# Compressed interaction network over gathered embeddings, with a three-layer dense head

A Trainium2 kernel in raw Bass, and a series of changes to it. Each change is traced through the code, then its result is given.

The kernel handles 512 samples as four chunks of 128, and each chunk as sixteen tiles of eight samples by sixteen embedding positions. Pool gathers embedding rows into `rows1`, multiplies some feature pairs and folds second-layer sums; ACT copies rows and drains PSUM; DVE multiplies the other pairs and accumulates; PE runs the transposes and matmuls; SP issues the DMAs that build `factor` and the shifted `pairs`. While the tiles of chunk `c` run, the `EVENTS` table places the last layers of chunk `c - 1` and the preparation of chunk `c + 1` between them. The two `aux` PSUM banks are shared through numbered uses: `aux_full` counts fills, and `aux_drained` counts releases per bank. All order between engines comes from explicit semaphores, some of which start with a `sem_inc` that stands for free slots.

## The inputs

The reference program's inputs, by name, type and shape:

~~~text
dense_ctx: float32 [512, 16]
ids: int32 [512, 39]
tbl_0: float32 [1000, 16]
tbl_1: float32 [1000, 16]
tbl_2: float32 [1250, 16]
tbl_3: float32 [1000, 16]
tbl_4: float32 [1250, 16]
tbl_5: float32 [12500, 16]
tbl_6: float32 [12500, 16]
tbl_7: float32 [1250, 16]
tbl_8: float32 [125000, 16]
tbl_9: float32 [1000, 16]
tbl_10: float32 [125000, 16]
tbl_11: float32 [12500, 16]
tbl_12: float32 [12500, 16]
tbl_13: float32 [125000, 16]
tbl_14: float32 [1250, 16]
tbl_15: float32 [1000, 16]
tbl_16: float32 [125000, 16]
tbl_17: float32 [1250, 16]
tbl_18: float32 [12500, 16]
tbl_19: float32 [1250, 16]
tbl_20: float32 [125000, 16]
tbl_21: float32 [1000, 16]
tbl_22: float32 [12500, 16]
tbl_23: float32 [125000, 16]
tbl_24: float32 [1000, 16]
tbl_25: float32 [1000, 16]
tbl_26: float32 [12500, 16]
tbl_27: float32 [12500, 16]
tbl_28: float32 [1250, 16]
tbl_29: float32 [12500, 16]
tbl_30: float32 [12500, 16]
tbl_31: float32 [12500, 16]
tbl_32: float32 [125000, 16]
tbl_33: float32 [12500, 16]
tbl_34: float32 [1250, 16]
tbl_35: float32 [125000, 16]
tbl_36: float32 [1000, 16]
tbl_37: float32 [1250, 16]
tbl_38: float32 [12500, 16]
W_top1: float32 [400, 512]
b_top1: float32 [512]
W_top2: float32 [512, 256]
b_top2: float32 [256]
W_top3: float32 [256, 1]
L0_rec_f0: float32 [1521, 128]
L0_rec_f1: float32 [4992, 128]
L0_rec_f2: float32 [4992, 128]
~~~

## The kernel

This version passes the check below.

~~~python
import concourse.bass as bass
from concourse import mybir
from contextlib import ExitStack
B, F0, D, M = 512, 39, 16, 128
CH = 128
NCH = B // CH
TB = 128 // D
TPC = CH // TB
POS = CH * D
FP = F0 + 1
NS = (F0 + 1) // 2
SPT = 3
NK = -(-NS // SPT)
PAIR_ROWS = [F0 * len(range(k, NS, NK)) for k in range(NK)]
FACTOR_START = [-NK * j % F0 for j in range(SPT)]
PER = SPT * F0 + NK - 1
LATE = 7
NG = POS // 512
GT = TPC // NG
GB = CH // NG
GROUPS = [list(range(f, min(f + 4, F0))) for f in range(0, F0, 4)]
NQ = len(GROUPS)
RING = 5
ACT_Q = [0, 2, 3, 5, 6, 8]
DVE_Q = [q for q in range(NQ) if q not in ACT_Q]
NA = len(ACT_Q)
PRODS = 3
GRAM_AFTER = 8
STEPS = [("scale", [1, 0]), ("scale", [4]), ("add", [2, 3]), ("add", [5]), ("scale", [7]),
         ("add", [6]), ("scale", [9]), ("add", [8])]
NSTEPS = len(STEPS)
def step_of(q):
    return next(i for i, (_, used) in enumerate(STEPS) if q in used)
def step_before(i):
    earlier = [n for n in range(i) if STEPS[n][0] == STEPS[i][0]]
    return earlier[-1] + 1 if earlier else 0
EVENTS = [(0, "x0P", NG - 1), (0, "x0T", 0), (0, "layer3", 0), (1, "mlp1", 0), (2, "mlp2", 0),
          (3, "mlp3", 0), (5, "layer1", 0), (6, "x0P", 0), (9, "layer1", 1), (10, "x0P", 1), (13, "layer1", 2),
          (14, "x0P", 2), (15, "layer1", 3),
          (15, "rows", 0)]
VPAIRS, VPAIRS_AFTER, PPAIRS_AFTER = 3, {1: 0, 5: 1, 9: 2, 13: 3}, {3: 0, 7: 1, 11: 2, 14: 3}
PPAIRS = NK - VPAIRS
GATHERS = [4, 4, 4, 1, 2, 5, 4, 1, 2, 5, 4, 1, 2, 0, 0, 0]
assert sum(GATHERS) == F0
TAIL = ["layer3", "mlp1", "mlp2", "mlp3"]
X0T_USES = D // 4
PROLOGUE = [("x0T", 0)] + [("x0P", g) for g in range(NG - 1)] + [("layer1", g) for g in range(NG)]
def zero(c):
    return isinstance(c, int) and c == 0
PROLOGUE_LAYER1 = D // 4 + NG - 1
def uses_of(what):
    return {"x0T": X0T_USES, "rows": 0}.get(what, 1)
def events(first, last):
    out, n = [], 0
    for tile, what, g in EVENTS:
        if (first and what in TAIL) or (last and what not in TAIL and (what, g) != ("x0P", NG - 1)):
            continue
        out.append((tile, what, g, n))
        n += uses_of(what)
    return out, n
USES = events(False, False)[1]
USES0 = sum(uses_of(what) for what, _ in PROLOGUE)
BASE = USES0 + events(True, False)[1] - USES
assert USES % 2 == 0 and BASE > 0
def layer1_use(c, g):
    if zero(c):
        return (PROLOGUE_LAYER1 + g, 0)
    n = BASE - USES + next(n for _, what, group, n in events(False, False)[0] if (what, group) == ("layer1", g))
    assert n >= 0
    return (n, c)
def bank_of(use):
    return use[0] % 2
def filled(use):
    return use[1] * USES + (use[0] + 1)
def free_before(use):
    return use[1] * (USES // 2) + use[0] // 2
def taken_out(use):
    return use[1] * (USES // 2) + (use[0] // 2 + 1)
def build(nc, t):
    fp32, fp32r, i32, u32 = mybir.dt.float32, mybir.dt.float32r, mybir.dt.int32, mybir.dt.uint32
    ALU, ACT, AX = mybir.AluOpType, mybir.ActivationFunctionType, mybir.AxisListType
    ctx = ExitStack()
    with ctx:
        def sb(name, shape, dt=fp32):
            return ctx.enter_context(nc.sbuf_tensor(name, shape, dt))
        def sem(name):
            return ctx.enter_context(nc.semaphore(name))
        row_ids = sb("row_ids", [CH, 2, F0], i32)
        rows1 = sb("rows1", [CH, F0, D])
        rows = sb("rows", [CH, PER, D])
        x0per = sb("x0per", [PER, CH, D])
        factor = sb("factor", [SPT * F0, 2, 512])
        pairs = sb("pairs", [SPT * F0, 2, NK, 512])
        x0pos = sb("x0pos", [128, TPC, FP])
        x0diag = sb("x0diag", [128, 2, GT, TB, FP])
        x1h = sb("x1h", [M, POS], fp32r)
        x1l = sb("x1l", [M, POS], fp32r)
        w1 = sb("w1", [SPT * F0, NK, M])
        w2h = sb("w2h", [M, F0, M], fp32r)
        w2l = sb("w2l", [M, F0, M], fp32r)
        w3 = sb("w3", [M, F0, M])
        prod = sb("prod", [128, PRODS, 512])
        scaled = sb("scaled", [128, 2, 512])
        added = sb("added", [128, 2, 512])
        both = sb("both", [128, 512])
        x2 = sb("x2", [128, GT, M])
        gram = sb("gram", [M, FP, CH])
        w2raw = gram[:, 0:F0, :]
        periods = rows[:, 0:SPT * F0, :].rearrange("p (j f) d -> p j f d", f=F0)
        EARLY_F, LATE_F = slice(0, F0 - LATE), slice(F0 - LATE, F0)
        w1t = prod[0:SPT * F0, 0:2, :].rearrange("p a n -> p (a n)")[:, 0:NK * M].rearrange("p (k m) -> p k m", m=M)
        sum1 = sb("sum1", [M, NCH, CH])
        sum2 = sb("sum2", [M, CH])
        s3 = sb("s3", [M, CH])
        denseT = sb("denseT", [D, B])
        wt1 = sb("wt1", [128, 3, 512])
        wt1d = sb("wt1d", [D, 512])
        bt1 = sb("bt1", [128, 4])
        wt2 = sb("wt2", [128, 4, 256])
        bt2 = sb("bt2", [128, 2])
        wt3 = sb("wt3", [128, 2])
        h1 = sb("h1", [128, 4, CH])
        h2 = sb("h2", [128, 2, CH])
        y = sb("y", [1, B])
        ident = sb("ident", [128, 128])
        rowmask = sb("rowmask", [128, TB])
        ybank = [ctx.enter_context(nc.psum_tensor(f"ybank{i}", [128, 512], fp32)) for i in range(RING)]
        aux = [ctx.enter_context(nc.psum_tensor(f"aux{i}", [128, 512], fp32)) for i in range(2)]
        gbank = ctx.enter_context(nc.psum_tensor("gbank", [128, 512], fp32))
        w1_in, w2_in, w3_in, top_in = sem("w1_in"), sem("w2_in"), sem("w3_in"), sem("top_in")
        ids_in = sem("ids_in")
        next_ids_in = sem("next_ids_in")
        early_in, late_in = sem("early_in"), sem("late_in")
        rows_copied = sem("rows_copied")
        const_step = sem("const_step")
        w1_step = sem("w1_step")
        x0per_ready = sem("x0per_ready")
        factor_in = [sem("factor_in0"), sem("factor_in1")]
        shifted_in = [[sem(f"shifted_in{p}_{k}") for k in range(NK)] for p in range(2)]
        ppairs_ready = sem("ppairs_ready")
        vpairs_ready = sem("vpairs_ready")
        x0pos_ready = sem("x0pos_ready")
        diag_ready = sem("diag_ready")
        w2h_ready, w2l_ready = sem("w2h_ready"), sem("w2l_ready")
        x1h_ready = sem("x1h_ready")
        x1_ready = sem("x1_ready")
        y_ready = sem("y_ready")
        prod_ready = sem("prod_ready")
        acc_step = sem("acc_step")
        joined = sem("joined")
        folded = sem("folded")
        x2_ready = sem("x2_ready")
        gram_ready = sem("gram_ready")
        gram_drained = sem("gram_drained")
        aux_full = sem("aux_full")
        aux_drained = [sem("aux_drained0"), sem("aux_drained1")]
        out_done = sem("out_done")
        CONSTS = 6
        block = ctx.enter_context(nc.Block())
        def multiplied(c, g, k):
            if zero(c):
                return vpairs_ready, g * NK + k + 1
            if k < VPAIRS:
                return vpairs_ready, c * (NG * VPAIRS) + (NG * (NK - VPAIRS) + g * VPAIRS + k + 1)
            return ppairs_ready, c * (NG * PPAIRS) + ((g - NG) * PPAIRS + k - VPAIRS + 1)
        def slot_count(c, g, dmas):
            return c * (NG // 2 * 16 * dmas) + (g // 2 + 1) * 16 * dmas
        @block.sync
        def _(sp):
            sp.dma_start(row_ids[:, 0, :], t["ids"][0:CH, :]).then_inc(ids_in, 16)
            sp.dma_start(w1[:], t["w1a"]).then_inc(w1_in, 16)
            sp.dma_start(w1t[:, 1:NK, :], t["w1b"][:, 1:NK, :]).then_inc(w1_in, 16)
            sp.dma_start(w1t[F0:, 0, :], t["w1b"][F0:, 0, :]).then_inc(w1_in, 16)
            sp.dma_start(row_ids[:, 1, :], t["ids"][CH:2 * CH, :]).then_inc(next_ids_in, 16)
            def shift(c, g):
                if g == 0:
                    sp.wait_ge(x0per_ready, c + 1)
                if g >= 2:
                    sp.wait_ge(aux_full, filled(layer1_use(c, g - 2)))
                elif not zero(c):
                    sp.wait_ge(x1_ready, c * NG + (g - 1))
                for j, start in enumerate(FACTOR_START):
                    sp.dma_start(factor[j * F0:(j + 1) * F0, g % 2, :],
                                 x0per[start:start + F0, g * GB:(g + 1) * GB, :].rearrange("p b d -> p (b d)")
                                 ).then_inc(factor_in[g % 2], 16)
                for k in range(1, NK):
                    sp.dma_start(pairs[0:PAIR_ROWS[k], g % 2, k, :],
                                 x0per[k:k + PAIR_ROWS[k], g * GB:(g + 1) * GB, :].rearrange("p b d -> p (b d)")
                                 ).then_inc(shifted_in[g % 2][k], 16)
            def next_ids(c):
                sp.wait_ge(rows_copied, c)
                sp.dma_start(row_ids[:, 1, :], t["ids"][bass.ds(c * CH, CH), :]).then_inc(next_ids_in, 16)
            for g in range(NG):
                shift(0, g)
            with sp.Fori(1, NCH - 1) as c:
                for g in range(NG):
                    if g == 0:
                        next_ids(c + 1)
                    shift(c, g)
            for g in range(NG):
                shift(NCH - 1, g)
            last_use = (BASE + events(False, True)[1] + len(TAIL) - 1, NCH - 1)
            sp.wait_ge(aux_drained[bank_of(last_use)], taken_out(last_use))
            sp.dma_start(t["out"].rearrange("b o -> o b"), y[:]).then_inc(out_done, 16)
            sp.wait_ge(out_done, 16)
        @block.gpsimd
        def _(pool):
            def gather(slot, features):
                for f in features:
                    nc.gpsimd.indirect_dma_start(
                        rows1[:, f, :], None, t["tables"][f],
                        bass.IndirectOffsetOnAxis(ap=row_ids[:, slot, f:f + 1].bitcast(u32), axis=0)
                        ).then_inc(early_in if f < F0 - LATE else late_in, 16)
            def multiply_pairs(c, g):
                pool.wait_ge(factor_in[g % 2], slot_count(c, g, SPT))
                for k in range(VPAIRS, NK):
                    n = PAIR_ROWS[k]
                    pool.wait_ge(shifted_in[g % 2][k], slot_count(c, g, 1))
                    nc.gpsimd.tensor_tensor(pairs[0:n, g % 2, k, :], pairs[0:n, g % 2, k, :], factor[0:n, g % 2, :],
                                            ALU.mult).then_inc(ppairs_ready, 1)
            def spread_x0(c, g):
                if not zero(c) or g >= 2:
                    pool.wait_ge(gram_ready, c * TPC + ((g - 1) * GT + TPC))
                pool.wait_ge(x0pos_ready, c * NG + (g + 1))
                for i in range(GT):
                    last = nc.gpsimd.tensor_tensor(
                        x0diag[:, g % 2, i, :, :], x0pos[:, g * GT + i, :].unsqueeze(1).broadcast_to([128, TB, FP]),
                        rowmask[:].unsqueeze(2).broadcast_to([128, TB, FP]), ALU.mult)
                last.then_inc(diag_ready, 1)
            def fold(c, tt):
                slot = tt % 2
                done = c * TPC + tt
                pool.wait_ge(acc_step, c * (TPC * NSTEPS) + (tt + 2) * NSTEPS)
                nc.gpsimd.tensor_tensor(both[:], scaled[:, slot, :], added[:, slot, :], ALU.add).then_inc(joined, 1)
                pool.wait_ge(joined, done + 3)
                nc.gpsimd.tensor_tensor(both[:, 0:256], both[:, 0:256], both[:, 256:512], ALU.add).then_inc(folded, 1)
                pool.wait_ge(folded, done + 1)
                pool.wait_ge(gram_ready, done + (TPC - GT + 1))
                nc.gpsimd.tensor_tensor(x2[:, tt % GT, :], both[:, 0:128], both[:, 128:256],
                                        ALU.add).then_inc(x2_ready, 1)
            pool.sem_inc(joined, 2)
            pool.wait_ge(ids_in, 16)
            gather(0, range(F0))
            nc.gpsimd.memset(ident[:], 0.0).then_inc(const_step, 1)
            nc.gpsimd.memset(rowmask[:], 1.0).then_inc(const_step, 1)
            nc.gpsimd.memset(x0pos[:, :, F0:FP], 1.0).then_inc(const_step, 1)
            pool.wait_ge(const_step, 3)
            nc.gpsimd.affine_select(out=ident[:], in_=ident[:], compare_op=ALU.not_equal, fill=1.0, base=0,
                                    pattern=[[-1, 128]], channel_multiplier=1).then_inc(const_step, 1)
            nc.gpsimd.affine_select(out=rowmask[:], in_=rowmask[:], compare_op=ALU.is_ge, fill=0.0, base=0,
                                    pattern=[[-D, TB]], channel_multiplier=1).then_inc(const_step, 1)
            pool.wait_ge(const_step, 5)
            nc.gpsimd.affine_select(out=rowmask[:], in_=rowmask[:], compare_op=ALU.is_ge, fill=0.0, base=D - 1,
                                    pattern=[[D, TB]], channel_multiplier=-1).then_inc(const_step, 1)
            pool.wait_ge(const_step, CONSTS)
            pool.wait_ge(next_ids_in, 16)
            pool.wait_ge(rows_copied, 1)
            gather(1, range(F0))
            spread_x0(0, 0)
            def chunk(c, gathers, last):
                for tt in range(TPC):
                    g, i = tt // GT, tt % GT
                    if tt == 0 and gathers:
                        pool.wait_ge(next_ids_in, c * 16 + 32)
                        pool.wait_ge(rows_copied, c + 2)
                    fold(c, tt)
                    if i == 0 and g + 1 < NG:
                        spread_x0(c, g + 1)
                    elif i == 0 and not last:
                        spread_x0(c + 1, 0)
                    if tt in PPAIRS_AFTER and not last:
                        multiply_pairs(c + 1, PPAIRS_AFTER[tt])
                    if gathers:
                        gather(1, range(sum(GATHERS[:tt]), sum(GATHERS[:tt + 1])))
            with pool.Fori(0, NCH - 2) as c:
                chunk(c, True, False)
            chunk(NCH - 2, False, False)
            chunk(NCH - 1, False, True)
        @block.tensor
        def _(pe):
            def take_aux(use):
                if not (zero(use[1]) and use[0] < 2):
                    pe.wait_ge(aux_drained[bank_of(use)], free_before(use))
                return aux[bank_of(use)]
            def wait_use(use):
                pe.wait_ge(aux_drained[bank_of(use)], taken_out(use))
            def x0_transposed(c, g, use):
                pe.wait_ge(rows_copied, c + 1)
                for u in range(X0T_USES):
                    bank = take_aux((use[0] + u, use[1]))
                    for j in range(4):
                        last = nc.tensor.transpose(bank[0:PER, j * CH:(j + 1) * CH],
                                                   rows[:, :, 4 * u + j], ident[:])
                    last.then_inc(aux_full, 1)
            def wait_positions(c, use):
                pe.wait_ge(x0per_ready, c + 1)
                pe.wait_ge(aux_drained[bank_of(use)], free_before(use))
            def x0_positions(c, g, use):
                for i in range(GT):
                    tt = g * GT + i
                    last = nc.tensor.transpose(
                        aux[bank_of(use)][:, i * FP:i * FP + F0],
                        x0per[0:F0, tt * TB:(tt + 1) * TB, :].rearrange("p b d -> p (b d)"), ident[0:F0, 0:F0])
                last.then_inc(aux_full, 1)
            def layer1(c, g, use):
                bank = take_aux(use)
                for k, n in enumerate(PAIR_ROWS):
                    pe.wait_ge(*multiplied(c, g, k))
                    last = nc.tensor.matmul(bank[:], w1[0:n, k, :], pairs[0:n, g % 2, k, :],
                                            start=(k == 0), stop=(k == NK - 1))
                last.then_inc(aux_full, 1)
            def gram_product(c, tt):
                g, i = tt // GT, tt % GT
                if i == 0:
                    pe.wait_ge(diag_ready, c * NG + (g + 1))
                pe.wait_ge(x2_ready, c * TPC + (tt + 1))
                pe.wait_ge(gram_drained, c * TPC + (tt + 1))
                nc.tensor.matmul(gbank[:, 0:TB * FP], x2[:, i, :],
                                 x0diag[:, g % 2, i, :, :].rearrange("p r f -> p (r f)"),
                                 start=True, stop=True).then_inc(gram_ready, 1)
            def tile(c, tt):
                if tt % GT == 0:
                    pe.wait_ge(x1_ready, c * NG + (tt // GT + 1))
                for q, feats in enumerate(GROUPS):
                    before, back = (q - RING, 1) if q >= RING else (q - RING + NQ, 0)
                    if before in ACT_Q:
                        pe.wait_ge(prod_ready, c * (TPC * NA) + ((tt + back) * NA + ACT_Q.index(before) + 1))
                    else:
                        pe.wait_ge(acc_step, c * (TPC * NSTEPS) + ((tt + back) * NSTEPS + step_of(before) + 1))
                    n = len(feats) * M
                    out = ybank[q % RING][:, 0:n]
                    pos = slice(tt * 128, (tt + 1) * 128)
                    high = w2h[:, feats[0]:feats[-1] + 1, :].rearrange("p f m -> p (f m)")
                    low = w2l[:, feats[0]:feats[-1] + 1, :].rearrange("p f m -> p (f m)")
                    nc.tensor.matmul(out, x1h[:, pos], high, start=True, stop=False)
                    nc.tensor.matmul(out, x1h[:, pos], low, start=False, stop=False)
                    nc.tensor.matmul(out, x1l[:, pos], high, start=False, stop=True).then_inc(y_ready, 1)
                    if q == GRAM_AFTER and not (zero(c) and tt == 0):
                        gram_product(c, tt - 1)
            def layer3(c, g, use):
                pe.wait_ge(gram_drained, (c + 1) * TPC + 1)
                bank = take_aux(use)
                for f in range(F0):
                    last = nc.tensor.matmul(bank[:, 0:CH], w3[:, f, :], gram[:, f, :],
                                            start=(f == 0), stop=(f == F0 - 1))
                last.then_inc(aux_full, 1)
            def mlp1(c, g, use, before):
                wait_use(before)
                bank = take_aux(use)
                for i in range(4):
                    cols = slice(i * 128, (i + 1) * 128)
                    nc.tensor.matmul(bank[:, cols], wt1[:, 1, cols], sum2[:], start=True, stop=False)
                    nc.tensor.matmul(bank[:, cols], wt1[:, 0, cols],
                                     sum1[:, bass.ds(c, 1), :].rearrange("p c b -> p (c b)"), start=False, stop=False)
                    nc.tensor.matmul(bank[:, cols], wt1[:, 2, cols], s3[:], start=False, stop=False)
                    last = nc.tensor.matmul(bank[:, cols], wt1d[:, cols], denseT[:, bass.ds(c * CH, CH)],
                                            start=False, stop=True)
                last.then_inc(aux_full, 1)
            def mlp2(c, g, use, before):
                wait_use(before)
                bank = take_aux(use)
                for i in range(2):
                    for k in range(4):
                        last = nc.tensor.matmul(bank[:, i * CH:(i + 1) * CH], wt2[:, k, i * 128:(i + 1) * 128],
                                                h1[:, k, :], start=(k == 0), stop=(k == 3))
                last.then_inc(aux_full, 1)
            def mlp3(c, g, use, before):
                wait_use(before)
                bank = take_aux(use)
                for k in range(2):
                    last = nc.tensor.matmul(bank[0:1, 0:CH], wt3[:, k:k + 1], h2[:, k, :],
                                            start=(k == 0), stop=(k == 1))
                last.then_inc(aux_full, 1)
            prep = {"x0T": x0_transposed, "x0P": x0_positions, "layer1": layer1}
            mlp = {"mlp1": mlp1, "mlp2": mlp2, "mlp3": mlp3}
            def keep_busy(matmuls):
                for _ in range(matmuls):
                    nc.tensor.matmul(gbank[:], w1[:, 0, :], w1[:, 0:4, :].rearrange("p k m -> p (k m)"),
                                     start=True, stop=True)
            pe.sem_inc(gram_ready, TPC)
            pe.wait_ge(w1_step, 2)
            pe.wait_ge(early_in, 16 * (F0 - LATE))
            keep_busy(4)
            pe.wait_ge(const_step, CONSTS)
            use = (0, 0)
            for what, g in PROLOGUE:
                if what == "x0P":
                    wait_positions(0, use)
                if (what, g) == ("layer1", 0):
                    keep_busy(3)
                prep[what](0, g, use)
                use = (use[0] + uses_of(what), 0)
            pe.wait_ge(w2h_ready, 1)
            pe.wait_ge(w2l_ready, 1)
            pe.wait_ge(w3_in, 16)
            pe.wait_ge(top_in, 16 * 7)
            def chunk(c, first, last):
                todo, _ = events(first, last)
                base = (USES0, 0) if first else (BASE, c)
                tail_use = None
                for tt in range(TPC):
                    for after, what, g, n in todo:
                        if after == tt and what == "x0P":
                            back = g == NG - 1
                            if not back:
                                wait_positions(c + 1, (base[0] + n - 0, base[1]))
                    tile(c, tt)
                    for after, what, g, n in todo:
                        use = (base[0] + n, base[1])
                        if after != tt or what == "rows":
                            continue
                        if what == "layer3":
                            layer3(c - 1, g, use)
                            tail_use = use
                        elif what in mlp:
                            mlp[what](c - 1, g, use, tail_use)
                            tail_use = use
                        elif what == "x0P" and g == NG - 1:
                            x0_positions(c, g, use)
                        else:
                            prep[what](c + 1, g, use)
            def finish(c):
                pe.wait_ge(gram_drained, c * TPC + TPC)
                keep_busy(4)
                gram_product(c, TPC - 1)
                use = (BASE + events(False, True)[1], c)
                layer3(c, 0, use)
                for what in TAIL[1:]:
                    before, use = use, (use[0] + 1, c)
                    mlp[what](c, 0, use, before)
            chunk(0, True, False)
            with pe.Fori(1, NCH - 1) as c:
                chunk(c, False, False)
            chunk(NCH - 1, False, True)
            finish(NCH - 1)
        @block.scalar
        def _(act):
            act.dma_start(w2raw, t["f1"].rearrange("(f g) m -> g f m", g=M)).then_inc(w2_in, 16)
            act.dma_start(w3[:], t["f2"].rearrange("(f g) m -> g f m", g=M)).then_inc(w3_in, 16)
            act.dma_start(wt1[:], t["wt1"][0:384, :].rearrange("(k p) n -> p k n", p=128)).then_inc(top_in, 16)
            act.dma_start(wt1d[:], t["wt1"][384:400, :]).then_inc(top_in, 16)
            act.dma_start(wt2[:], t["wt2"].rearrange("(k p) n -> p k n", p=128)).then_inc(top_in, 16)
            act.dma_start(bt1[:], t["bt1"]).then_inc(top_in, 16)
            act.dma_start(bt2[:], t["bt2"]).then_inc(top_in, 16)
            act.dma_start(wt3[:], t["wt3"]).then_inc(top_in, 16)
            act.dma_start(denseT[:], t["denseT"]).then_inc(top_in, 16)
            act.sem_inc(prod_ready, NA)
            act.sem_inc(gram_drained, 1)
            act.wait_ge(w2_in, 16)
            nc.scalar.copy(w2h[:], w2raw).then_inc(w2h_ready, 1)
            def copy_rows(c):
                act.wait_ge(early_in, (c + 1) * (16 * (F0 - LATE)))
                for j in range(SPT):
                    nc.scalar.copy(periods[:, j, EARLY_F, :], rows1[:, EARLY_F, :])
                nc.scalar.copy(rows[:, SPT * F0:PER, :], rows1[:, 0:PER - SPT * F0, :])
                act.wait_ge(late_in, (c + 1) * (16 * LATE))
                nc.scalar.copy(periods[:, :, LATE_F, :], rows1[:, LATE_F, :].unsqueeze(1)
                               .broadcast_to([CH, SPT, LATE, D])).then_inc(rows_copied, 1)
            def x0_transposed(c, g, use):
                if isinstance(c, int) and c == 1:
                    act.wait_ge(*multiplied(0, NG - 1, NK - 1))
                elif not isinstance(c, int):
                    act.wait_ge(*multiplied(c - 1, NG - 1, VPAIRS - 1))
                    act.wait_ge(*multiplied(c - 1, NG - 1, NK - 1))
                for u in range(X0T_USES):
                    now = (use[0] + u, use[1])
                    act.wait_ge(aux_full, filled(now))
                    nc.scalar.copy(x0per[:, :, 4 * u:4 * (u + 1)].rearrange("p b d -> p d b"),
                                   aux[bank_of(now)][0:PER, :].rearrange("p (d b) -> p d b", d=4)
                                   ).then_inc(aux_drained[bank_of(now)], 1)
                for now in ((use[0] + X0T_USES - 2, use[1]), (use[0] + X0T_USES - 1, use[1])):
                    act.wait_ge(aux_drained[bank_of(now)], taken_out(now))
                act.sem_inc(x0per_ready, 1)
            def x0_positions(c, g, use):
                if not zero(c):
                    act.wait_ge(x2_ready, c * TPC + ((g + 1) * GT - TPC))
                    act.wait_ge(diag_ready, c * NG + (g + 1 - NG))
                act.wait_ge(aux_full, filled(use))
                nc.scalar.copy(x0pos[:, g * GT:(g + 1) * GT, 0:F0],
                               aux[bank_of(use)][:, 0:GT * FP].rearrange("p (t f) -> p t f", f=FP)[:, :, 0:F0]
                               ).then_inc(aux_drained[bank_of(use)], 1)
                act.wait_ge(aux_drained[bank_of(use)], taken_out(use))
                act.sem_inc(x0pos_ready, 1)
            def layer1(c, g, use):
                act.wait_ge(aux_full, filled(use))
                nc.scalar.copy(x1h[:, 512 * g:512 * (g + 1)], aux[bank_of(use)][:]).then_inc(x1h_ready, 1)
            def gram_out(c, tt):
                act.wait_ge(gram_ready, c * TPC + tt + (TPC + 1))
                col = (TPC - 1) * TB if isinstance(tt, int) and tt < 0 else tt * TB
                nc.scalar.copy(gram[:, :, bass.ds(col, TB)].rearrange("p f r -> p r f"),
                               gbank[:, 0:TB * FP].rearrange("p (r f) -> p r f", f=FP)).then_inc(gram_drained, 1)
            def tile(c, tt, with_gram):
                for i, q in enumerate(ACT_Q):
                    ahead = NSTEPS if i >= PRODS else 0
                    act.wait_ge(acc_step, c * (TPC * NSTEPS) + tt * NSTEPS + (ahead + step_of(ACT_Q[(i - PRODS) % NA]) + 1))
                    act.wait_ge(y_ready, c * (TPC * NQ) + tt * NQ + (q + 1))
                    for j, f in enumerate(GROUPS[q]):
                        last = nc.scalar.activation(prod[:, i % PRODS, j * M:(j + 1) * M],
                                                    ybank[q % RING][:, j * M:(j + 1) * M], ACT.Copy,
                                                    scale=x0pos[:, bass.ds(tt, 1), f:f + 1].rearrange("p t f -> p (t f)"))
                    last.then_inc(prod_ready, 1)
                    if q == GRAM_AFTER and with_gram:
                        gram_out(c, tt - 1)
            def layer3(c, g, use):
                act.wait_ge(gram_drained, (c + 1) * TPC + 1)
                nc.scalar.copy(sum2[:], gram[:, F0, :])
                act.wait_ge(aux_full, filled(use))
                nc.scalar.copy(s3[:], aux[bank_of(use)][:, 0:CH]).then_inc(aux_drained[bank_of(use)], 1)
            def mlp1(c, g, use):
                act.wait_ge(aux_full, filled(use))
                for i in range(4):
                    last = nc.scalar.activation(h1[:, i, :], aux[bank_of(use)][:, i * CH:(i + 1) * CH], ACT.Relu,
                                                bias=bt1[:, i:i + 1])
                last.then_inc(aux_drained[bank_of(use)], 1)
            def mlp2(c, g, use):
                act.wait_ge(aux_full, filled(use))
                for i in range(2):
                    last = nc.scalar.activation(h2[:, i, :], aux[bank_of(use)][:, i * CH:(i + 1) * CH], ACT.Relu,
                                                bias=bt2[:, i:i + 1])
                last.then_inc(aux_drained[bank_of(use)], 1)
            def mlp3(c, g, use):
                act.wait_ge(aux_full, filled(use))
                nc.scalar.copy(y[:, bass.ds(c * CH, CH)],
                               aux[bank_of(use)][0:1, 0:CH]).then_inc(aux_drained[bank_of(use)], 1)
            prep = {"x0T": x0_transposed, "x0P": x0_positions, "layer1": layer1}
            tail = {"layer3": layer3, "mlp1": mlp1, "mlp2": mlp2, "mlp3": mlp3}
            copy_rows(0)
            use = (0, 0)
            for what, g in PROLOGUE:
                prep[what](0, g, use)
                use = (use[0] + uses_of(what), 0)
            copy_rows(1)
            act.wait_ge(top_in, 16 * 7)
            def chunk(c, first, last, copies):
                todo, _ = events(first, last)
                base = (USES0, 0) if first else (BASE, c)
                tt = 0
                while tt < TPC:
                    if tt % GT == 0:
                        act.wait_ge(x0pos_ready, c * NG + (tt // GT + 1))
                    stop = min([after for after, *_ in todo if after >= tt] + [(tt // GT + 1) * GT - 1]) + 1
                    if stop - tt == 1 or tt == 0:
                        tile(c, tt, not (first and tt == 0))
                        stop = tt + 1
                    else:
                        with act.Fori(tt, stop) as i:
                            tile(c, i, True)
                    for after, what, g, n in todo:
                        use = (base[0] + n, base[1])
                        if after != stop - 1:
                            continue
                        if what == "rows":
                            if copies:
                                copy_rows(c + 2)
                        elif what in tail:
                            tail[what](c - 1, g, use)
                        else:
                            prep[what](c if (what, g) == ("x0P", NG - 1) else c + 1, g, use)
                    tt = stop
            def finish(c):
                gram_out(c, TPC - 1)
                use = (BASE + events(False, True)[1], c)
                for what in TAIL:
                    tail[what](c, 0, use)
                    use = (use[0] + 1, c)
            chunk(0, True, False, True)
            with act.Fori(1, NCH - 2) as c:
                chunk(c, False, False, True)
            chunk(NCH - 2, False, False, False)
            chunk(NCH - 1, False, True, False)
            finish(NCH - 1)
        @block.vector
        def _(dve):
            dve.sem_inc(acc_step, NSTEPS)
            nc.vector.memset(w1t[0:F0, 0, :], 0.0).then_inc(w1_step, 1)
            dve.wait_ge(w1_step, 1)
            dve.wait_ge(w1_in, 16 * 3)
            nc.vector.tensor_tensor(w1[:], w1[:], w1t[:], ALU.add).then_inc(w1_step, 1)
            dve.wait_ge(w2h_ready, 1)
            nc.vector.tensor_tensor(w2l[:], w2raw, w2h[:].bitcast(fp32), ALU.subtract).then_inc(w2l_ready, 1)
            def multiply_pairs(c, g, tiles):
                for k in range(tiles):
                    n = PAIR_ROWS[k]
                    if k == 0:
                        dve.wait_ge(factor_in[g % 2], slot_count(c, g, SPT))
                        shifted = x0per[0:n, g * GB:(g + 1) * GB, :].rearrange("p b d -> p (b d)")
                    else:
                        dve.wait_ge(shifted_in[g % 2][k], slot_count(c, g, 1))
                        shifted = pairs[0:n, g % 2, k, :]
                    nc.vector.tensor_tensor(pairs[0:n, g % 2, k, :], shifted, factor[0:n, g % 2, :],
                                            ALU.mult).then_inc(vpairs_ready, 1)
            def layer1(c, g, use):
                cols = slice(512 * g, 512 * (g + 1))
                dve.wait_ge(x1h_ready, c * NG + (g + 1))
                bank = aux[bank_of(use)]
                nc.vector.tensor_tensor(x1l[:, cols], bank[:], x1h[:, cols].bitcast(fp32),
                                        ALU.subtract).then_inc(x1_ready, 1)
                nc.vector.tensor_reduce(sum1[:, bass.ds(c, 1), g * GB:(g + 1) * GB].rearrange("p c b -> p (c b)"),
                                        bank[:].rearrange("p (b d) -> p b d", d=D), AX.X,
                                        ALU.add).then_inc(aux_drained[bank_of(use)], 1)
            multiply_pairs(0, 0, NK)
            for g in range(NG):
                if g + 1 < NG:
                    multiply_pairs(0, g + 1, NK)
                layer1(0, g, layer1_use(0, g))
            def tiles(c, g, start, stop):
                with dve.Fori(start // 2, stop // 2) as pair:
                    for slot in range(2):
                        tile(c, g, pair * 2 + slot, slot)
            def tile(c, g, tt, slot):
                done = c * (TPC * NSTEPS) + (tt + 1) * NSTEPS
                groups = c * (TPC * NQ) + tt * NQ
                products = c * (TPC * NA) + (tt + 1) * NA
                dve.wait_ge(x0pos_ready, c * NG + (g + 1))
                def product(q):
                    i = ACT_Q.index(q)
                    dve.wait_ge(prod_ready, products + (i + 1))
                    return prod[:, i % PRODS, :]
                dve.wait_ge(joined, c * TPC + tt + 1)
                for i, (kind, used) in enumerate(STEPS):
                    if step_before(i):
                        dve.wait_ge(acc_step, done + step_before(i))
                    if kind == "scale":
                        q = used[0]
                        start = product(used[1]) if len(used) > 1 else scaled[:, slot, :]
                        dve.wait_ge(y_ready, groups + (q + 1))
                        for j, f in enumerate(GROUPS[q]):
                            cols = slice(j * M, (j + 1) * M)
                            last = nc.vector.scalar_tensor_tensor(
                                out=scaled[:, slot, cols], in0=ybank[q % RING][:, cols],
                                scalar=x0pos[:, bass.ds(tt, 1), f:f + 1].rearrange("p t f -> p (t f)"),
                                in1=start[:, cols], op0=ALU.mult, op1=ALU.add)
                    else:
                        terms = [product(q) for q in used]
                        last = nc.vector.tensor_tensor(
                            added[:, slot, :], terms[0], terms[1] if len(terms) > 1 else added[:, slot, :], ALU.add)
                    last.then_inc(acc_step, 1)
            def chunk(c, first, last):
                after = {tile + 1: g for tile, what, g, _ in events(first, last)[0] if what == "layer1"}
                start = 0
                for stop in range(2, TPC + 1, 2):
                    if stop % GT == 0 or stop in after or stop - 1 in VPAIRS_AFTER:
                        tiles(c, start // GT, start, stop)
                        start = stop
                    if stop - 1 in VPAIRS_AFTER and not last:
                        multiply_pairs(c + 1, VPAIRS_AFTER[stop - 1], VPAIRS)
                    if stop in after:
                        layer1(c + 1, after[stop], layer1_use(c + 1, after[stop]))
            chunk(0, True, False)
            with dve.Fori(1, NCH - 1) as c:
                chunk(c, False, False)
            chunk(NCH - 1, False, True)
def pair_rows():
    pairs = [[((i - NK * j) % F0, (i + k) % F0) for k in range(NK)] for j in range(SPT) for i in range(F0)]
    return [[f * F0 + g for f, g in p] for p in pairs], [[g * F0 + f for f, g in p] for p in pairs]
def kernel(**inputs):
    import numpy as np
    import concourse.bacc as bacc
    from concourse.bass_utils import run_bass_kernel_spmd
    nc = bacc.Bacc("TRN2", target_bir_lowering=False, num_devices=1)
    arrays = {}
    def dram(name, a):
        a = np.ascontiguousarray(a)
        name = f"in_{name}"
        arrays[name] = a
        return nc.dram_tensor(name, a.shape, mybir.dt.from_np(a.dtype), kind="ExternalInput").ap()
    first, second = pair_rows()
    f0 = np.asarray(inputs["L0_rec_f0"])
    t = {
        "ids": dram("ids", inputs["ids"]),
        "tables": [dram(f"table{f}", inputs[f"tbl_{f}"]) for f in range(F0)],
        "w1a": dram("w1a", f0[first]),
        "w1b": dram("w1b", f0[second]),
        "f1": dram("f1", inputs["L0_rec_f1"]),
        "f2": dram("f2", inputs["L0_rec_f2"]),
        "denseT": dram("denseT", np.asarray(inputs["dense_ctx"]).T),
        "wt1": dram("wt1", inputs["W_top1"]),
        "wt2": dram("wt2", inputs["W_top2"]),
        "bt1": dram("bt1", np.asarray(inputs["b_top1"]).reshape(4, 128).T),
        "bt2": dram("bt2", np.asarray(inputs["b_top2"]).reshape(2, 128).T),
        "wt3": dram("wt3", np.asarray(inputs["W_top3"]).reshape(2, 128).T),
        "out": nc.dram_tensor("out", (B, 1), mybir.dt.float32, kind="ExternalOutput").ap(),
    }
    build(nc, t)
    r = run_bass_kernel_spmd(nc, [arrays], core_ids=[0])
    return r.results[0]["out"]
~~~

## The check

Each version is built for the chip and then run in the instruction-level simulator with its race detector on. The run must end, and the outputs must be finite and agree with the reference within bounds. A version can fail by a data race (a PSUM bank conflict among them), a semaphore race, a deadlock, NaN or inf, wrong values, a read of memory that it has not written, or a refusal by the build. The simulator fills memory that was never written with NaN and refuses most reads of bytes that still belong to an earlier tile.

## Change 1, to the kernel above

~~~diff
--- before.py
+++ after.py
@@ -34,13 +34,12 @@
 def step_before(i):
     earlier = [n for n in range(i) if STEPS[n][0] == STEPS[i][0]]
     return earlier[-1] + 1 if earlier else 0
-EVENTS = [(0, "x0P", NG - 1), (0, "x0T", 0), (0, "layer3", 0), (1, "mlp1", 0), (2, "mlp2", 0),
+EVENTS = [(0, "x0P", NG - 1), (0, "rows", 0), (0, "layer3", 0), (1, "x0T", 0), (1, "mlp1", 0), (2, "mlp2", 0),
           (3, "mlp3", 0), (5, "layer1", 0), (6, "x0P", 0), (9, "layer1", 1), (10, "x0P", 1), (13, "layer1", 2),
-          (14, "x0P", 2), (15, "layer1", 3),
-          (15, "rows", 0)]
-VPAIRS, VPAIRS_AFTER, PPAIRS_AFTER = 3, {1: 0, 5: 1, 9: 2, 13: 3}, {3: 0, 7: 1, 11: 2, 14: 3}
+          (14, "x0P", 2), (15, "layer1", 3)]
+VPAIRS, VPAIRS_AFTER, PPAIRS_AFTER = 3, {3: 0, 7: 1, 11: 2, 13: 3}, {3: 0, 7: 1, 11: 2, 14: 3}
 PPAIRS = NK - VPAIRS
-GATHERS = [4, 4, 4, 1, 2, 5, 4, 1, 2, 5, 4, 1, 2, 0, 0, 0]
+GATHERS = [0, 4, 4, 0, 1, 5, 4, 0, 1, 5, 4, 0, 1, 5, 0, 5]
 assert sum(GATHERS) == F0
 TAIL = ["layer3", "mlp1", "mlp2", "mlp3"]
 X0T_USES = D // 4
@@ -260,7 +259,7 @@
             def chunk(c, gathers, last):
                 for tt in range(TPC):
                     g, i = tt // GT, tt % GT
-                    if tt == 0 and gathers:
+                    if tt == 1 and gathers:
                         pool.wait_ge(next_ids_in, c * 16 + 32)
                         pool.wait_ge(rows_copied, c + 2)
                     fold(c, tt)
@@ -448,7 +447,7 @@
             act.sem_inc(gram_drained, 1)
             act.wait_ge(w2_in, 16)
             nc.scalar.copy(w2h[:], w2raw).then_inc(w2h_ready, 1)
-            def copy_rows(c):
+            def copy_rows(c, g, use):
                 act.wait_ge(early_in, (c + 1) * (16 * (F0 - LATE)))
                 for j in range(SPT):
                     nc.scalar.copy(periods[:, j, EARLY_F, :], rows1[:, EARLY_F, :])
@@ -502,9 +501,8 @@
                     if q == GRAM_AFTER and with_gram:
                         gram_out(c, tt - 1)
             def layer3(c, g, use):
-                act.wait_ge(gram_drained, (c + 1) * TPC + 1)
+                act.wait_ge(aux_full, filled(use))
                 nc.scalar.copy(sum2[:], gram[:, F0, :])
-                act.wait_ge(aux_full, filled(use))
                 nc.scalar.copy(s3[:], aux[bank_of(use)][:, 0:CH]).then_inc(aux_drained[bank_of(use)], 1)
             def mlp1(c, g, use):
                 act.wait_ge(aux_full, filled(use))
@@ -522,16 +520,15 @@
                 act.wait_ge(aux_full, filled(use))
                 nc.scalar.copy(y[:, bass.ds(c * CH, CH)],
                                aux[bank_of(use)][0:1, 0:CH]).then_inc(aux_drained[bank_of(use)], 1)
-            prep = {"x0T": x0_transposed, "x0P": x0_positions, "layer1": layer1}
+            prep = {"rows": copy_rows, "x0T": x0_transposed, "x0P": x0_positions, "layer1": layer1}
             tail = {"layer3": layer3, "mlp1": mlp1, "mlp2": mlp2, "mlp3": mlp3}
-            copy_rows(0)
+            copy_rows(0, 0, None)
             use = (0, 0)
             for what, g in PROLOGUE:
                 prep[what](0, g, use)
                 use = (use[0] + uses_of(what), 0)
-            copy_rows(1)
             act.wait_ge(top_in, 16 * 7)
-            def chunk(c, first, last, copies):
+            def chunk(c, first, last):
                 todo, _ = events(first, last)
                 base = (USES0, 0) if first else (BASE, c)
                 tt = 0
@@ -549,10 +546,7 @@
                         use = (base[0] + n, base[1])
                         if after != stop - 1:
                             continue
-                        if what == "rows":
-                            if copies:
-                                copy_rows(c + 2)
-                        elif what in tail:
+                        if what in tail:
                             tail[what](c - 1, g, use)
                         else:
                             prep[what](c if (what, g) == ("x0P", NG - 1) else c + 1, g, use)
@@ -563,11 +557,10 @@
                 for what in TAIL:
                     tail[what](c, 0, use)
                     use = (use[0] + 1, c)
-            chunk(0, True, False, True)
-            with act.Fori(1, NCH - 2) as c:
-                chunk(c, False, False, True)
-            chunk(NCH - 2, False, False, False)
-            chunk(NCH - 1, False, True, False)
+            chunk(0, True, False)
+            with act.Fori(1, NCH - 1) as c:
+                chunk(c, False, False)
+            chunk(NCH - 1, False, True)
             finish(NCH - 1)
         @block.vector
         def _(dve):
~~~

The change runs `copy_rows` for the next chunk at tile 0, moves `x0T` to tile 1, re-spaces the gathers and pair products, and has ACT's `layer3` wait on `aux_full` alone. Two things are to be checked: whether `rows_copied` and `next_ids_in` still order every use of `rows` and `rows1` without a circular wait, and whether `aux_full` implies `gram` is complete before `sum2` is copied.

ACT runs `copy_rows(c + 1)` between tiles 0 and 1 of chunks 0, 1 and 2, which takes `rows_copied` to `c + 2`. The last reader of `rows` is PE's `x0_transposed` for chunk `c`, and ACT has already waited for `aux_full` on all four of its uses. `GATHERS[0]` is 0 and Pool waits for `rows_copied` at `c + 2` at tile 1, so no new gather touches `rows1` or fills `early_in` too soon.

ACT's tile 0 needs PE's and DVE's tile 0 and, after the first chunk, the last fold of the preceding chunk; none of these waits for `rows_copied` at `c + 2`. DVE's `joined` count of `c * TPC + 1` is met by the initial 2 and earlier folds. The gathers awaited were issued in the preceding chunk or prologue. SP reaches the matching `next_ids` after `shift(c, NG - 1)`, which needs only work of an earlier chunk or the prologue. No wait points back.

PE's `layer3` waits for `gram_drained` at `(c + 1) * TPC + 1`, the initial 1 plus sixteen drains per chunk, before any matmul. Its last matmul raises `aux_full`, so that count implies all of `gram` is written before `sum2` is copied.

Verdict: it passes the check.

Result: the version passed the check.

## Change 2, to the kernel above

~~~diff
--- before.py
+++ after.py
@@ -344,18 +344,25 @@
                     last = nc.tensor.matmul(bank[:, 0:CH], w3[:, f, :], gram[:, f, :],
                                             start=(f == 0), stop=(f == F0 - 1))
                 last.then_inc(aux_full, 1)
-            def mlp1(c, g, use, before):
-                wait_use(before)
+            def mlp1_start(c, use):
                 bank = take_aux(use)
                 for i in range(4):
                     cols = slice(i * 128, (i + 1) * 128)
-                    nc.tensor.matmul(bank[:, cols], wt1[:, 1, cols], sum2[:], start=True, stop=False)
                     nc.tensor.matmul(bank[:, cols], wt1[:, 0, cols],
-                                     sum1[:, bass.ds(c, 1), :].rearrange("p c b -> p (c b)"), start=False, stop=False)
-                    nc.tensor.matmul(bank[:, cols], wt1[:, 2, cols], s3[:], start=False, stop=False)
-                    last = nc.tensor.matmul(bank[:, cols], wt1d[:, cols], denseT[:, bass.ds(c * CH, CH)],
-                                            start=False, stop=True)
+                                     sum1[:, bass.ds(c, 1), :].rearrange("p c b -> p (c b)"), start=(i == 0), stop=False)
+                    nc.tensor.matmul(bank[:, cols], wt1d[:, cols], denseT[:, bass.ds(c * CH, CH)],
+                                     start=False, stop=False)
+            def mlp1_rest(c, use, before):
+                wait_use(before)
+                bank = aux[bank_of(use)]
+                for i in range(4):
+                    cols = slice(i * 128, (i + 1) * 128)
+                    nc.tensor.matmul(bank[:, cols], wt1[:, 1, cols], sum2[:], start=False, stop=False)
+                    last = nc.tensor.matmul(bank[:, cols], wt1[:, 2, cols], s3[:], start=False, stop=(i == 3))
                 last.then_inc(aux_full, 1)
+            def mlp1(c, g, use, before):
+                mlp1_start(c, use)
+                mlp1_rest(c, use, before)
             def mlp2(c, g, use, before):
                 wait_use(before)
                 bank = take_aux(use)
~~~

The change splits `mlp1` into `mlp1_start` and `mlp1_rest`, issuing the `sum1` and `denseT` matmuls before `wait_use(before)` and setting `start` on only the first matmul in the bank. Two things are to be checked: whether that one `start` makes all four column blocks begin from a fresh sum, and whether `sum1` and the `aux` bank are ready without `wait_use(before)`.

All matmuls of `mlp1` write one `aux` bank in four disjoint 128-column blocks over 128 partitions. Only the `wt1[:, 0, cols]` matmul with `i == 0` sets `start`. The Trainium skill, in "PSUM — Partial Sum Buffer", states that this clears the written bits of the whole bank over the quadrants written. Blocks 1 to 3 therefore find clear bits and overwrite, and the `wt1d` matmul and both matmuls of `mlp1_rest` then add. Nothing else writes the bank between the two halves.

`mlp1_start` still calls `take_aux(use)`, which waits until every earlier use of that bank is drained. `sum1` is written by DVE's `tensor_reduce`, which raises `aux_drained`. Chunk `c - 1` had its reductions a chunk or more earlier, and PE has since waited at `free_before` for later uses of both banks. `denseT` and the weights are covered by `pe.wait_ge(top_in, 16 * 7)`.

`sum2` and `s3` are read only in `mlp1_rest`, after `wait_use(before)`. The `aux_full` increment sits on its last matmul, so ACT reads complete sums.

Verdict: it passes the check.

Result: the version passed the check.

## Change 3, on top of change 1

~~~diff
--- before.py
+++ after.py
@@ -419,11 +419,19 @@
                         else:
                             prep[what](c + 1, g, use)
             def finish(c):
+                use = (BASE + events(False, True)[1], c)
                 pe.wait_ge(gram_drained, c * TPC + TPC)
-                keep_busy(4)
-                gram_product(c, TPC - 1)
-                use = (BASE + events(False, True)[1], c)
-                layer3(c, 0, use)
+                bank = take_aux(use)
+                known = slice(0, CH - TB)
+                for f in range(F0):
+                    if f == 2 * F0 // 3:
+                        gram_product(c, TPC - 1)
+                    nc.tensor.matmul(bank[:, known], w3[:, f, :], gram[:, f, known], start=(f == 0), stop=(f == F0 - 1))
+                pe.wait_ge(gram_drained, c * TPC + (TPC + 1))
+                for f in range(F0):
+                    last = nc.tensor.matmul(bank[:, CH - TB:CH], w3[:, f, :], gram[:, f, CH - TB:CH],
+                                            start=(f == 0), stop=(f == F0 - 1))
+                last.then_inc(aux_full, 1)
                 for what in TAIL[1:]:
                     before, use = use, (use[0] + 1, c)
                     mlp[what](c, 0, use, before)
~~~

The change splits the final third-layer product in `finish`, computing the columns in `known` around the last `gram_product` and the remaining `TB` columns afterwards in the same bank. Two things are to be checked: whether the second group's `start` leaves the sums in `known` intact, and whether the `gram_drained` waits cover exactly the `gram` columns each group reads.

Both groups write the same `aux` bank, columns 0 to 119 first and 120 to 127 second. All 39 matmuls of the first group precede the second group's `start`, and none after it writes `known`. The Trainium skill, in "PSUM — Partial Sum Buffer", says a starting matmul clears written bits over the bank, not data. The finished sums stay, and the last eight columns begin fresh. `gram_product`, issued at `f == 26`, writes `gbank`, so it cannot disturb the open group.

For chunk 3 the first wait is for `gram_drained` at 64: the initial 1 plus 63 `gram_out` copies, the last of them tile 14. Fifteen tiles of `TB` = 8 columns make exactly the 120 in `known`. ACT's remaining `gram_out` writes columns 120 to 127, disjoint from what PE is reading.

That copy waits for `gram_ready` at 80, which is the initial 16 plus 64 products, and PE issues the 64th before waiting for 65. The second group starts after that count, and `aux_full` follows its last matmul, so `sum2` and `s3` are complete when ACT copies them.

Verdict: it passes the check.

Result: the version passed the check.

## Change 4, on top of change 2

~~~diff
--- before.py
+++ after.py
@@ -37,11 +37,14 @@
 EVENTS = [(0, "x0P", NG - 1), (0, "x0T", 0), (0, "layer3", 0), (1, "mlp1", 0), (2, "mlp2", 0),
           (3, "mlp3", 0), (5, "layer1", 0), (6, "x0P", 0), (9, "layer1", 1), (10, "x0P", 1), (13, "layer1", 2),
           (14, "x0P", 2), (15, "layer1", 3),
-          (15, "rows", 0)]
-VPAIRS, VPAIRS_AFTER, PPAIRS_AFTER = 3, {1: 0, 5: 1, 9: 2, 13: 3}, {3: 0, 7: 1, 11: 2, 14: 3}
+          (15, "rows", 2)]
+VPAIRS = 3
+VPAIRS_AFTER, FIRST_VPAIRS_AFTER = {1: 0, 5: 1, 9: 2, 13: 3}, {3: 0, 5: 1, 9: 2, 13: 3}
+PPAIRS_AFTER = {3: 0, 7: 1, 11: 2, 14: 3}
 PPAIRS = NK - VPAIRS
-GATHERS = [4, 4, 4, 1, 2, 5, 4, 1, 2, 5, 4, 1, 2, 0, 0, 0]
+GATHERS = [4, 4, 2, 1, 2, 5, 4, 1, 2, 5, 4, 1, 2, 2, 0, 0]
 assert sum(GATHERS) == F0
+FIRST_EVENTS = [(0, "x0P", NG - 1), (0, "rows", 1), (1, "x0T", 0)] + [e for e in EVENTS if e[0] > 0]
 TAIL = ["layer3", "mlp1", "mlp2", "mlp3"]
 X0T_USES = D // 4
 PROLOGUE = [("x0T", 0)] + [("x0P", g) for g in range(NG - 1)] + [("layer1", g) for g in range(NG)]
@@ -52,7 +55,7 @@
     return {"x0T": X0T_USES, "rows": 0}.get(what, 1)
 def events(first, last):
     out, n = [], 0
-    for tile, what, g in EVENTS:
+    for tile, what, g in FIRST_EVENTS if first else EVENTS:
         if (first and what in TAIL) or (last and what not in TAIL and (what, g) != ("x0P", NG - 1)):
             continue
         out.append((tile, what, g, n))
@@ -149,6 +152,7 @@
         acc_step = sem("acc_step")
         joined = sem("joined")
         folded = sem("folded")
+        vfolded = sem("vfolded")
         x2_ready = sem("x2_ready")
         gram_ready = sem("gram_ready")
         gram_drained = sem("gram_drained")
@@ -258,7 +262,7 @@
             gather(1, range(F0))
             spread_x0(0, 0)
             def chunk(c, gathers, last):
-                for tt in range(TPC):
+                for tt in range(TPC - 1 if last else TPC):
                     g, i = tt // GT, tt % GT
                     if tt == 0 and gathers:
                         pool.wait_ge(next_ids_in, c * 16 + 32)
@@ -427,12 +431,16 @@
                         else:
                             prep[what](c + 1, g, use)
             def finish(c):
+                use = (BASE + events(False, True)[1], c)
+                after = (use[0] + 1, c)
+                mlp1_start(c, after)
                 pe.wait_ge(gram_drained, c * TPC + TPC)
-                keep_busy(4)
+                keep_busy(1)
                 gram_product(c, TPC - 1)
-                use = (BASE + events(False, True)[1], c)
                 layer3(c, 0, use)
-                for what in TAIL[1:]:
+                mlp1_rest(c, after, use)
+                use = after
+                for what in TAIL[2:]:
                     before, use = use, (use[0] + 1, c)
                     mlp[what](c, 0, use, before)
             chunk(0, True, False)
@@ -536,7 +544,6 @@
             for what, g in PROLOGUE:
                 prep[what](0, g, use)
                 use = (use[0] + uses_of(what), 0)
-            copy_rows(1)
             act.wait_ge(top_in, 16 * 7)
             def chunk(c, first, last, copies):
                 todo, _ = events(first, last)
@@ -558,7 +565,7 @@
                             continue
                         if what == "rows":
                             if copies:
-                                copy_rows(c + 2)
+                                copy_rows(c + g)
                         elif what in tail:
                             tail[what](c - 1, g, use)
                         else:
@@ -644,19 +651,34 @@
                     last.then_inc(acc_step, 1)
             def chunk(c, first, last):
                 after = {tile + 1: g for tile, what, g, _ in events(first, last)[0] if what == "layer1"}
+                multiply_after = FIRST_VPAIRS_AFTER if first else VPAIRS_AFTER
                 start = 0
                 for stop in range(2, TPC + 1, 2):
-                    if stop % GT == 0 or stop in after or stop - 1 in VPAIRS_AFTER:
+                    if stop % GT == 0 or stop in after or stop - 1 in multiply_after:
                         tiles(c, start // GT, start, stop)
                         start = stop
-                    if stop - 1 in VPAIRS_AFTER and not last:
-                        multiply_pairs(c + 1, VPAIRS_AFTER[stop - 1], VPAIRS)
+                    if stop - 1 in multiply_after and not last:
+                        multiply_pairs(c + 1, multiply_after[stop - 1], VPAIRS)
                     if stop in after:
                         layer1(c + 1, after[stop], layer1_use(c + 1, after[stop]))
+            def fold_last():
+                slot, tiles = (TPC - 1) % 2, NCH * TPC
+                dve.wait_ge(acc_step, (tiles + 1) * NSTEPS)
+                nc.vector.tensor_tensor(scaled[:, slot, :], scaled[:, slot, :], added[:, slot, :],
+                                        ALU.add).then_inc(vfolded, 1)
+                dve.wait_ge(vfolded, 1)
+                nc.vector.tensor_tensor(scaled[:, slot, 0:256], scaled[:, slot, 0:256], scaled[:, slot, 256:512],
+                                        ALU.add).then_inc(vfolded, 1)
+                dve.wait_ge(vfolded, 2)
+                dve.wait_ge(gram_ready, tiles - GT + TPC)
+                dve.wait_ge(x2_ready, tiles - 1)
+                nc.vector.tensor_tensor(x2[:, (TPC - 1) % GT, :], scaled[:, slot, 0:128], scaled[:, slot, 128:256],
+                                        ALU.add).then_inc(x2_ready, 1)
             chunk(0, True, False)
             with dve.Fori(1, NCH - 1) as c:
                 chunk(c, False, False)
             chunk(NCH - 1, False, True)
+            fold_last()
 def pair_rows():
     pairs = [[((i - NK * j) % F0, (i + k) % F0) for k in range(NK)] for j in range(SPT) for i in range(F0)]
     return [[f * F0 + g for f, g in p] for p in pairs], [[g * F0 + f for f, g in p] for p in pairs]
~~~

The change moves `copy_rows(1)` into the first chunk through `FIRST_EVENTS`, folds the last tile on DVE in `fold_last`, and issues `mlp1_start` before the final `layer3`. Two things are to be checked: whether every wait on `rows_copied` in the first chunk can be met with `copy_rows(1)` there, and whether `fold_last` orders its accesses to `scaled`, `added` and `x2` against the other engines.

`FIRST_EVENTS` has `(0, "rows", 1)`, so ACT calls `copy_rows(0 + 1)` after tile 0, and `rows_copied` becomes 2. Its gathers were issued in Pool's prologue, behind a wait for `rows_copied` at 1. Pool's next wait on that semaphore, before `fold(0, 0)`, needs 2, beside `next_ids_in` at 32; SP's `next_ids(2)` supplies the latter after the same count. PE's `x0T` now comes after tile 1. Tile 0 needs no fold: `joined` starts at 2 and the first tile has no `gram_product`. All three waits are met.

`fold_last` waits for `acc_step` at 520, the initial 8 plus 64 tiles of 8 steps. DVE's tile 15 already waited for `joined` at 64, which includes Pool's `fold` of tile 13, the last Pool reader of slot 1. Tile 14 uses slot 0, and Pool no longer folds tile 15. `vfolded` orders the three additions.

`gram_ready` at 76 means 60 products, so tile 11 has released `x2` slot 3. `x2_ready` at 63 puts DVE's increment last, giving PE its 64. `mlp1_start` uses bank 1 while `layer3` uses bank 0, so their sums stay apart.

Verdict: it passes the check.

Result: the version passed the check.

## Change 5, on top of change 4

~~~diff
--- before.py
+++ after.py
@@ -55,7 +55,7 @@
     return {"x0T": X0T_USES, "rows": 0}.get(what, 1)
 def events(first, last):
     out, n = [], 0
-    for tile, what, g in FIRST_EVENTS if first else EVENTS:
+    for tile, what, g in EVENTS:
         if (first and what in TAIL) or (last and what not in TAIL and (what, g) != ("x0P", NG - 1)):
             continue
         out.append((tile, what, g, n))
~~~

The change makes `events` iterate over `EVENTS` for every chunk, so the first chunk no longer takes its list from `FIRST_EVENTS`. Two things are to be checked: whether `copy_rows(1)` is still issued so that `rows_copied` reaches the count awaited by `x0_transposed` for chunk 1, and whether the `aux` use numbers of the first chunk still agree across the engines.

The version it starts from calls `copy_rows(0)` in ACT's prologue, and the entry `(0, "rows", 1)` in `FIRST_EVENTS` is its only source of `copy_rows(1)`. `EVENTS` holds one `rows` entry, `(15, "rows", 2)`, so chunk 0 now issues only `copy_rows(2)`, after tile 15. It also places `x0T` after tile 0.

After tile 0 PE transposes the last `x0P` group and enters `x0_transposed` for chunk 1, where `pe.wait_ge(rows_copied, c + 1)` needs 2. The count is 1. ACT drains that `x0P` and enters its own `x0_transposed`, which waits for `aux_full` at `filled((12, 0))`, 13. PE has made 11 fills in the prologue and one for `x0P`, so the count is 12 and the next fill lies behind PE's wait. Every further `copy_rows` on ACT lies behind ACT's wait. PE waits for ACT and ACT for PE.

Use numbers do agree: `rows` takes none, and `x0T` holds 12 to 15 in either list. SP's `next_ids(2)` also needs `rows_copied` at 2, and Pool waits for its `next_ids_in`, so no other engine can open the circle.

Verdict: it deadlocks.

Result: the version deadlocked.

~~~text
DeadlockException: Deadlock detected!
simulate(): machine quiescent with 9 timeline(s) still parked — deadlock:
  Core 0: ACT waits for PE, PE waits for ACT.
  The program has branches, so an instruction said to be still to come may never run.
  Core 0: ACT is stuck at I-4376 (TensorCopy, kernel.py:483): aux_full (Sem145) is 12 and must be >= 13. PE I-1347 (Matmult, kernel.py:296) would add 1, but comes 4 instructions after I-1343, where PE is stuck; 35 more instructions would add to it.
  Core 0: PE is stuck at I-1343 (EventSemaphore, just before kernel.py:296): rows_copied (Sem108) is 1 and must be >= 2. ACT I-5549 (TensorCopy, kernel.py:472) would add 1, but comes 472 instructions after I-4376, where ACT is stuck; 1 more instruction would add to it.
[cut]
~~~

## Change 6, on top of change 4

~~~diff
--- before.py
+++ after.py
@@ -42,7 +42,9 @@
 VPAIRS_AFTER, FIRST_VPAIRS_AFTER = {1: 0, 5: 1, 9: 2, 13: 3}, {3: 0, 5: 1, 9: 2, 13: 3}
 PPAIRS_AFTER = {3: 0, 7: 1, 11: 2, 14: 3}
 PPAIRS = NK - VPAIRS
-GATHERS = [4, 4, 2, 1, 2, 5, 4, 1, 2, 5, 4, 1, 2, 2, 0, 0]
+SUMS_AFTER, LAST_SUM_AFTER = {6: 0, 10: 1, 15: 2}, 1
+SUM_STEPS = 1 + D.bit_length() - 1
+GATHERS = [4, 3, 3, 1, 2, 5, 2, 1, 2, 6, 2, 1, 2, 5, 0, 0]
 assert sum(GATHERS) == F0
 FIRST_EVENTS = [(0, "x0P", NG - 1), (0, "rows", 1), (1, "x0T", 0)] + [e for e in EVENTS if e[0] > 0]
 TAIL = ["layer3", "mlp1", "mlp2", "mlp3"]
@@ -147,6 +149,7 @@
         w2h_ready, w2l_ready = sem("w2h_ready"), sem("w2l_ready")
         x1h_ready = sem("x1h_ready")
         x1_ready = sem("x1_ready")
+        summed = sem("summed")
         y_ready = sem("y_ready")
         prod_ready = sem("prod_ready")
         acc_step = sem("acc_step")
@@ -242,6 +245,21 @@
                 pool.wait_ge(gram_ready, done + (TPC - GT + 1))
                 nc.gpsimd.tensor_tensor(x2[:, tt % GT, :], both[:, 0:128], both[:, 128:256],
                                         ALU.add).then_inc(x2_ready, 1)
+            def sum_x1(c, g, tiles):
+                steps = (c - 1) * (NG * SUM_STEPS) + g * SUM_STEPS
+                cols = slice(512 * g, 512 * (g + 1))
+                pool.wait_ge(x2_ready, tiles)
+                pool.wait_ge(x1_ready, c * NG + (g + 1))
+                nc.gpsimd.tensor_tensor(both[:], x1h[:, cols].bitcast(fp32), x1l[:, cols].bitcast(fp32),
+                                        ALU.add).then_inc(summed, 1)
+                x1 = both[:].rearrange("p (b d) -> p b d", d=D)
+                for i in range(1, SUM_STEPS):
+                    half = D >> i
+                    out = x1[:, :, 0:half] if half > 1 else \
+                        sum1[:, bass.ds(c, 1), g * GB:(g + 1) * GB].rearrange("p c b -> p b c")
+                    pool.wait_ge(summed, steps + i)
+                    nc.gpsimd.tensor_tensor(out, x1[:, :, 0:half], x1[:, :, half:2 * half], ALU.add).then_inc(summed, 1)
+                pool.wait_ge(summed, steps + SUM_STEPS)
             pool.sem_inc(joined, 2)
             pool.wait_ge(ids_in, 16)
             gather(0, range(F0))
@@ -261,7 +279,7 @@
             pool.wait_ge(rows_copied, 1)
             gather(1, range(F0))
             spread_x0(0, 0)
-            def chunk(c, gathers, last):
+            def chunk(c, gathers, first, last):
                 for tt in range(TPC - 1 if last else TPC):
                     g, i = tt // GT, tt % GT
                     if tt == 0 and gathers:
@@ -272,14 +290,19 @@
                         spread_x0(c, g + 1)
                     elif i == 0 and not last:
                         spread_x0(c + 1, 0)
+                    if tt in SUMS_AFTER and not last:
+                        sum_x1(c + 1, SUMS_AFTER[tt], c * TPC + (tt + 1))
+                    if tt == LAST_SUM_AFTER and not first:
+                        sum_x1(c, NG - 1, c * TPC + (tt + 1))
                     if tt in PPAIRS_AFTER and not last:
                         multiply_pairs(c + 1, PPAIRS_AFTER[tt])
                     if gathers:
                         gather(1, range(sum(GATHERS[:tt]), sum(GATHERS[:tt + 1])))
-            with pool.Fori(0, NCH - 2) as c:
-                chunk(c, True, False)
-            chunk(NCH - 2, False, False)
-            chunk(NCH - 1, False, True)
+            chunk(0, True, True, False)
+            with pool.Fori(1, NCH - 2) as c:
+                chunk(c, True, False, False)
+            chunk(NCH - 2, False, False, False)
+            chunk(NCH - 1, False, False, True)
         @block.tensor
         def _(pe):
             def take_aux(use):
@@ -607,11 +630,15 @@
                 cols = slice(512 * g, 512 * (g + 1))
                 dve.wait_ge(x1h_ready, c * NG + (g + 1))
                 bank = aux[bank_of(use)]
-                nc.vector.tensor_tensor(x1l[:, cols], bank[:], x1h[:, cols].bitcast(fp32),
-                                        ALU.subtract).then_inc(x1_ready, 1)
-                nc.vector.tensor_reduce(sum1[:, bass.ds(c, 1), g * GB:(g + 1) * GB].rearrange("p c b -> p (c b)"),
-                                        bank[:].rearrange("p (b d) -> p b d", d=D), AX.X,
-                                        ALU.add).then_inc(aux_drained[bank_of(use)], 1)
+                low = nc.vector.tensor_tensor(x1l[:, cols], bank[:], x1h[:, cols].bitcast(fp32), ALU.subtract)
+                if zero(c):
+                    low.then_inc(x1_ready, 1)
+                    nc.vector.tensor_reduce(sum1[:, c, g * GB:(g + 1) * GB], bank[:].rearrange("p (b d) -> p b d", d=D),
+                                            AX.X, ALU.add).then_inc(aux_drained[bank_of(use)], 1)
+                else:
+                    low.then_inc(aux_drained[bank_of(use)], 1)
+                    dve.wait_ge(aux_drained[bank_of(use)], taken_out(use))
+                    dve.sem_inc(x1_ready, 1)
             multiply_pairs(0, 0, NK)
             for g in range(NG):
                 if g + 1 < NG:
~~~

The change moves the `sum1` reduction for chunks after the first from DVE to Pool, where `sum_x1` adds `x1h` and `x1l` in `both` and halves the result in steps. Two things are to be checked: whether `both`, `x1h` and `x1l` are never overwritten while `sum_x1` needs them, and whether `mlp1_start` reads `sum1` only after Pool's writes, with no wait on `summed` in PE.

`sum_x1` follows `fold(c, tt)` and waits for `x2_ready` at `c * TPC + tt + 1`, so the fold has finished reading `both`. Its five steps are chained through `summed`, and the closing wait for `steps + SUM_STEPS` ends the last read before the next fold writes. `x1_ready` is raised after DVE's wait on `taken_out(use)`, so `x1h` and `x1l` are both written. DVE does each `layer1` before the tile that Pool's fold needs, so this wait is met.

Group 0 is summed at tile 6, group 1 at 10, group 2 at 15, and group 3 at tile 1 of the next chunk. The next `layer1` of a group overwrites its columns only after PE has waited for that group's `ppairs_ready`. Pool raises that later, past `sum_x1`'s closing wait.

For chunks after the first, the last write of `sum1[:, c]` is at tile 1 of chunk `c`. Pool issues `fold(c, 2)` only after it completes, and PE's `gram_product(c, 2)` waits for that fold's `x2_ready`. `mlp1_start` for chunk `c` comes in chunk `c + 1` or in `finish`. Chunk 0 is still reduced by DVE in the prologue.

Verdict: it passes the check.

Result: the version passed the check.

## Change 7, on top of change 3

~~~diff
--- before.py
+++ after.py
@@ -509,8 +509,9 @@
                     if q == GRAM_AFTER and with_gram:
                         gram_out(c, tt - 1)
             def layer3(c, g, use):
+                act.wait_ge(gram_drained, (c + 1) * TPC + 1)
+                nc.scalar.copy(sum2[:], gram[:, F0, :])
                 act.wait_ge(aux_full, filled(use))
-                nc.scalar.copy(sum2[:], gram[:, F0, :])
                 nc.scalar.copy(s3[:], aux[bank_of(use)][:, 0:CH]).then_inc(aux_drained[bank_of(use)], 1)
             def mlp1(c, g, use):
                 act.wait_ge(aux_full, filled(use))
~~~

The change has ACT's `layer3` wait on `gram_drained` and copy `sum2` from `gram` before it waits on `aux_full` and copies `s3`. Two things are to be checked: whether the previous chunk's `mlp1` matmuls have finished reading `sum2` before it is overwritten, and whether the `gram_drained` count is reached only when every column of `gram[:, F0, :]` for the chunk is written.

`sum2` is read by PE's `mlp1` and written by ACT's `layer3`. The `mlp1` of the preceding chunk is issued after tile 1, and ACT's own `mlp1` then waits for `aux_full`, raised by that product's last matmul. ACT reaches the next `layer3` fifteen tiles later, or in `finish`. The old readers are done without a wait on the new `aux_full`.

`gram_drained` starts at 1 and rises by one per `gram_out`. Chunk 0 drains fifteen times, its tile 15 is drained in tile 0 of chunk 1, and the pattern repeats, so `(c + 1) * TPC + 1` is reached with the sixteenth drain of chunk `c`. Each drain writes eight columns of every row including `F0`, so all 128 are present. In `finish` ACT's `gram_out` supplies the 65th count itself, so the wait adds no circle.

The Trainium skill, in "PSUM — Partial Sum Buffer", makes ScalarE's queue strict FIFO. The copy of `s3`, which raises `aux_drained`, follows the copy of `sum2`, so `wait_use(before)` covers both for PE's `mlp1`. The next `gram_out` is ordered after the `sum2` copy by waits: it waits for the `gram_ready` of a product that PE issues only after waiting for `prod_ready` from ACT's products behind that copy.

Verdict: it passes the check.

Result: the version passed the check.
